# A change to a kernel

A Trainium2 kernel in raw Bass. Each change is traced through the code before it is run; then its result is given, and at the end why.

## The inputs

From the reference program:

~~~python
kernel_name = 'mk_adj_preln_d4_adj_r2_c3cbf2'
~~~

The reference program's inputs, by name, type and shape:

~~~text
x: float32 [64, 128, 256]
adj: float32 [128, 128]
L0_gnn_Wq: float32 [256, 256]
L0_gnn_Wk: float32 [256, 256]
L0_gnn_Wv: float32 [256, 256]
L1_gnn_W: float32 [256, 256]
L1_gnn_a: float32 [512, 1]
L1_gnn_beta: float32 [1]
L2_gnn_weight: float32 [256, 256]
L2_gnn_bias: float32 [256]
L3_gnn_Wq: float32 [256, 256]
L3_gnn_bq: float32 [256]
L3_gnn_Wk: float32 [256, 256]
L3_gnn_bk: float32 [256]
L3_gnn_Wv: float32 [256, 256]
L3_gnn_bv: float32 [256]
L3_gnn_Wo: float32 [256, 256]
L3_gnn_bo: float32 [256]
~~~

## The kernel

This version passes the check below. Parts that the changes do not touch are left out, as marked.

~~~python
from contextlib import ExitStack
import numpy as np
import concourse.bass as bass
from concourse import mybir
F32 = mybir.dt.float32
F32R = mybir.dt.float32r
ALU = mybir.AluOpType
ACT = mybir.ActivationFunctionType
AX_X = mybir.AxisListType.X
def gnn_stack_kernel(nc, x, adj, w):
    GRAPHS, N, D = x.shape
    PAIRS = GRAPHS // 2
    C = D // 128
    HEADS = 8
# ... lines 15 to 17 left out
    ALPHA = 0.2
    QSCALE = float(HD) ** -0.5
    out = w["out"]
    assert N == 128 and C == 2 and HD == 32 and GRAPHS % 2 == 0
    with ExitStack() as ctx:
        def sb(name, shape, dt=F32):
# ... lines 24 to 39 stand in the diff
        mbias = sb("mbias", [128, N])
        wq3 = [sb(f"wq3_{k}", [128, C, D], F32R) for k in range(2)]
        wk3 = [sb(f"wk3_{k}", [128, C, D], F32R) for k in range(2)]
        wv3 = [sb(f"wv3_{k}", [128, C, D], F32R) for k in range(2)]
# ... lines 44 to 47 left out
        stats = sb("stats", [128, 2, 2, 6])
        mv = sb("mv", [128, 2, 2, 2])
        vare = sb("vare", [128, 2, 2])
        nmean = sb("nmean", [128, 2, 2])
        rstd = sb("rstd", [128, 2, 2])
        shift = sb("shift", [128, 2, 2])
        xn = sb("xn", [128, 2, D])
        xn2 = sb("xn2", [128, 2, D])
        hT = sb("hT", [128, C, 2, N])
# ... lines 57 to 64 stand in the diff
        rels = [sb(f"rels{k}", [128, 2, N], F32R) for k in range(2)]
        vals = [oTs[k][:, :, :, :].rearrange("p g c n -> p g (c n)") for k in range(2)]
        norm2 = sb("norm2", [128, 2])
        rnorm = sb("rnorm", [128, 2])
        wide = [sb(f"wide{g}", [128, HEADS, N]) for g in range(2)]
        prob = [sb(f"prob{g}", [128, HEADS, N]) for g in range(2)]
        probT = sb("probT", [128, HEADS, N])
        qT = sb("qT", [128, C, 2, N])
        kT = sb("kT", [128, C, 2, N])
# ... lines 74 to 79 stand in the diff
            return xs[:, bass.ds(2 * p, 2), :]
        def since(n):
            return max(n, 0) if isinstance(n, int) else n
        def moments(dve, p, dve_step, b=0):
            for g in range(2):
                ins = nc.vector.bn_stats(stats[:, b, g, :], x_of(p, g))
            ins.then_inc(dve_step, 1)
        def mean_variance(dve, p, dve_step, b=0):
            dve.wait_ge(dve_step, 1)
            dve.wait_ge(dve_step, 2 * p + 1)
            for g in range(2):
                ins = nc.vector.bn_aggr(mv[:, b, g, :], stats[:, b, g, :])
            ins.then_inc(dve_step, 1)
        def root_argument(dve, p, dve_step, stats_ready, b=0):
            dve.wait_ge(dve_step, 2 * p + 2)
            nc.vector.tensor_scalar(nmean[:, b, :], mv[:, b, :, 0], -1.0, None, ALU.mult)
            nc.vector.tensor_scalar(vare[:, b, :], mv[:, b, :, 1], EPS, None, ALU.add).then_inc(stats_ready, 1)
        def layer_norm_stats(dve, p, dve_step, stats_ready, b=0):
            moments(dve, p, dve_step, b)
            mean_variance(dve, p, dve_step, b)
            root_argument(dve, p, dve_step, stats_ready, b)
        def inverse_root(pool, p, stats_ready, rstd_ready, b=0):
            pool.wait_ge(stats_ready, p + 1)
            nc.gpsimd.tensor_tensor(rstd[:, b, :], vare[:, b, :], mhalf[:, :], ALU.pow).then_inc(rstd_ready, 1)
        def root_and_shift(pool, p, stats_ready, rstd_ready, shift_ready, b=0):
# ... lines 105 to 115 stand in the diff
        hT_flat = hT[:, :, :, :].rearrange("p c g n -> p (c g n)")
        x_first, x_second, x_loaded = sem("l0_x_first"), sem("l0_x_second"), sem("l0_x_loaded")
        xn_ready, tr_done, hT_ready = sem("l0_xn_ready"), sem("l0_tr_done"), sem("l0_hT_ready")
        t_done, tT_ready, v_done, v_ready = sem("l0_t_done"), sem("l0_tT_ready"), sem("l0_v_done"), sem("l0_v_ready")
        rel_done, relm_ready, relsq_ready = sem("l0_rel_done"), sem("l0_relm_ready"), sem("l0_relsq_ready")
        n2_ready, rn_ready = sem("l0_norm2_ready"), sem("l0_rnorm_ready")
        high_ready, low_ready = sem("l0_high_ready"), sem("l0_low_ready")
        stats_ready, rstd_ready = sem("l0_stats_ready"), sem("l0_rstd_ready")
        out_done, x_done, dstep = sem("l0_out_done"), sem("l0_x_done"), sem("l0_dve_step")
        l0_x_done = x_done
        w_high, v_high, relm_high, relm_low = sem("l0_w_high"), sem("l0_v_high"), sem("l0_relm_high"), sem("l0_relm_low")
        qk_loaded, v1_loaded, adj_loaded = sem("c_qk_loaded"), sem("c_v1_loaded"), sem("c_adj_loaded")
        rows_loaded = sem("c_rows_loaded")
        raw_loaded = [sem(f"c_raw_loaded{k}") for k in range(5)]
        c_zeros, c_ident, c_ones, c_mhalf = sem("c_zeros"), sem("c_ident"), sem("c_ones"), sem("c_mhalf")
        m_done, turned, wa_done, adjT_done = sem("c_m_done"), sem("c_turned"), sem("c_wa_done"), sem("c_adjT_done")
        c_high, c_low = sem("c_high"), sem("c_low")
        w1T_ready, deg_step, deg_root, adjn_ready = sem("c_w1T_ready"), sem("c_deg_step"), sem("c_deg_root"), sem("c_adjn_ready")
        FIRST = 4
        HT, MM, WV, W1, WA, AT = bank[0], bank[7], bank[3], bank[4], bank[5], bank[6]
        raw = [sb(f"raw{k}", [128, C, D]) for k in range(5)]
        with ExitStack() as cctx:
            def tmp(name, shape):
                return cctx.enter_context(nc.sbuf_tensor(name, shape, F32))
# ... lines 140 to 147 left out
            with nc.Block() as block:
# ... lines 149 to 201 left out
                def _(dve):
# ... lines 203 to 231 left out
                    dve.wait_ge(rstd_ready, 2)
# ... lines 233 to 235 left out
                    ins.then_inc(xn_ready, 1)
                    layer_norm_stats(dve, 2, dstep, stats_ready)
                    dve.wait_ge(adjT_done, 1)
                    nc.vector.tensor_scalar(nadjT[:, :], AT[:, 0:N], deg[:, 3:4], None, ALU.mult)
                    dve.wait_ge(rows_loaded, 96)
# ... lines 241 to 250 stand in the diff
                    act.dma_start(xs[:, 0:2, :], x[0:2, :, :].rearrange("g n d -> n g d")).then_inc(x_first, 16)
                    act.dma_start(xs[:, 2:2 * FIRST, :], x[2:2 * FIRST, :, :].rearrange("g n d -> n g d")).then_inc(x_second, 16)
                    for k, name in enumerate(("L2_gnn_bias", "L3_gnn_bv", "L3_gnn_bo")):
                        act.dma_start(rows[:, k, :], w[name].rearrange("(o n) -> o n", o=1).to_broadcast([128, D])).then_inc(rows_loaded, 16)
                    act.dma_start(beta[:, :], w["L1_gnn_beta"].rearrange("(o n) -> o n", o=1).to_broadcast([128, 1])).then_inc(rows_loaded, 16)
# ... lines 256 to 259 left out
                    nc.scalar.copy(m_qk[0][:, :, :], as_chunks(MM)).then_inc(c_high, 1)
                    act.wait_ge(tr_done, 1)
                    nc.scalar.activation(hT_high, HT[:, :], ACT.Relu).then_inc(high_ready, 1)
# ... lines 263 to 266 left out
        l1_stats_ready, l1_rstd_ready, l1_shift_ready = sem("l1_stats_ready"), sem("l1_rstd_ready"), sem("l1_shift_ready")
        l1_xn_ready, l1_tr_done, l1_hT_ready, l1_step = sem("l1_xn_ready"), sem("l1_tr_done"), sem("l1_hT_ready"), sem("l1_dve_step")
        l2_stats_ready, l2_rstd_ready, l2_shift_ready = sem("l2_stats_ready"), sem("l2_rstd_ready"), sem("l2_shift_ready")
        l2_xn_ready, l2_yt_done, l2_step = sem("l2_xn_ready"), sem("l2_yt_done"), sem("l2_dve_step")
        l2_high_ready, l2_yt_ready = sem("l2_high_ready"), sem("l2_yt_ready")
        yT_high = [yTs[b][0][:, :, :, :].rearrange("p c g n -> p (c g n)") for b in range(2)]
        yT_low = [yTs[b][1][:, :, :, :].rearrange("p c g n -> p (c g n)") for b in range(2)]
        l3_stats_ready, l3_rstd_ready, l3_step = sem("l3_stats_ready"), sem("l3_rstd_ready"), sem("l3_dve_step")
        l3_xn_ready, l3_tr_done, l3_high_ready, l3_low_ready = sem("l3_xn_ready"), sem("l3_tr_done"), sem("l3_high_ready"), sem("l3_low_ready")
        def relu_norm(act, p, b, dst, shift_ready):
            act.wait_ge(shift_ready, p + 1)
            for g in range(2):
# ... lines 279 to 284 stand in the diff
                for g in range(2):
                    ins = nc.tensor.matmul(ps[:, (2 * c + g) * N:(2 * c + g + 1) * N],
                                           src[:, g, c * 128:(c + 1) * 128], nadjT[:, :], start=True, stop=True)
            return ins
        def node_product(ps_g, weight, g):
            for c in range(C):
                ins = nc.tensor.matmul(ps_g, hT[:, c, g, :], weight[:, c, :], start=(c == 0), stop=(c == C - 1))
            return ins
# ... lines 293 to 306 left out
        HT, TT, VV, RR, NO, OO = bank[0:6]
        with nc.Block() as block:
# ... lines 309 to 316 left out
            def _(pe):
                def turn(p):
                    pe.wait_ge(xn_ready, p + 1)
                    pe.wait_ge(hT_ready, since(p))
                    transposes(HT).then_inc(tr_done, 1)
# ... lines 322 to 354 left out
                def step(p):
                    t_product(p)
                    turn(p + 1)
                    values(p)
                    relation(p)
                    outputs(p - 1)
# ... lines 361 to 373 left out
            def _(act):
# ... lines 375 to 401 left out
                def step(p):
                    copy_t(p)
                    relu_high(p + 1)
                    relu_T(p + 1)
                    copy_v(p)
                    relation_high(p)
                with act.Fori(0, PAIRS // 2 - 1) as j:
# ... lines 409 to 422 stand in the diff
                    pool.wait_ge(relm_ready, p + 1)
                    pool.wait_ge(out_done, since(p))
                    nc.gpsimd.tensor_tensor(relsq[:, :, :], relm[:, :, :], relm[:, :, :], ALU.mult).then_inc(relsq_ready, 1)
                def relation_low(p):
                    pool.wait_ge(relm_high, p + 1)
                    nc.gpsimd.tensor_tensor(rels[1][:, :, :], relm[:, :, :], rels[0][:, :, :].bitcast(F32),
                                            ALU.subtract).then_inc(relm_low, 1)
# ... lines 430 to 435 left out
                def step(p):
                    squares(p)
                    inverse_norm(p - 1)
                    relation_low(p)
                    inverse_root(pool, p + 3, stats_ready, rstd_ready)
                with pool.Fori(0, PAIRS // 2 - 2) as j:
                    step(2 * j + 1)
                    step(2 * j + 2)
                for n, p in enumerate(range(PAIRS - 3, PAIRS)):
# ... lines 445 to 451 stand in the diff
                def statistics(p):
                    if not isinstance(p, int):
                        dve.wait_ge(x_loaded, 16 * (p - FIRST) + 16)
                    layer_norm_stats(dve, p, dstep, stats_ready)
                def normalise(p):
                    dve.wait_ge(rstd_ready, p + 1)
                    dve.wait_ge(tr_done, since(p))
                    for g in range(2):
                        ins = nc.vector.tensor_scalar(xn[:, g, :], x_of(p, g), mv[:, 0, g, 0:1], rstd[:, 0, g:g + 1],
                                                      ALU.subtract, ALU.mult)
                    ins.then_inc(xn_ready, 1)
# ... lines 463 to 466 left out
                def mask(p):
                    dve.wait_ge(rel_done, p + 1)
                    dve.wait_ge(relsq_ready, since(p))
                    dve.wait_ge(relm_low, since(p))
                    nc.vector.tensor_tensor(relm[:, :, :], RR[:, 0:2 * N].rearrange("p (g n) -> p g n", g=2),
                                            adj_pair, ALU.mult).then_inc(relm_ready, 1)
# ... lines 473 to 493 left out
                def step(p):
                    low_part(p + 1)
                    mask(p)
                    normalise(p + 2)
                    low_v(p)
                    copy_norm2(p - 1)
                    statistics(p + 3)
                    update(p - 1)
# ... lines 502 to 504 left out
                for n, p in enumerate(range(PAIRS - 3, PAIRS)):
# ... lines 506 to 512 left out
                    if n < 2:
                        layer_norm_stats(dve, n, l1_step, l1_stats_ready, n % 2)
                    update(p - 1)
                dve.wait_ge(l1_xn_ready, 1)
                layer_norm_stats(dve, 2, l1_step, l1_stats_ready)
                copy_norm2(PAIRS - 1)
# ... lines 519 to 766 stand in the diff
            l2_x_done = x_done
# ... lines 768 to 774 stand in the diff
                    pe.wait_ge(yt_ready, since(p - 1))
                    gather_nodes(pe, YT[b], p, xnb[b], xn_ready).then_inc(yt_done, 1)
                def outputs(p, b):
                    pe.wait_ge(yt_ready, p + 1)
                    pe.wait_ge(x_done, since(p - 1))
                    for g in range(2):
# ... lines 781 to 792 stand in the diff
                        outputs(4 * j + i - 1, (i + 1) % 2)
                pe.wait_ge(l3_xn_ready, 1)
                transposes(TQ).then_inc(l3_tr_done, 1)
                outputs(PAIRS - 1, 1)
            @block.scalar
            def _(act):
                def normalise(p, b):
                    act.wait_ge(yt_done, since(p - 1))
                    relu_norm(act, p, b, xnb[b], shift_ready).then_inc(xn_ready, 1)
# ... lines 802 to 813 left out
                nc.scalar.activation(hT_high, TQ[:, :], ACT.Relu).then_inc(l3_high_ready, 1)
            @block.gpsimd
            def _(pool):
                def add_bias(p):
                    pool.wait_ge(xn_ready, p + 1)
# ... lines 819 to 825 stand in the diff
                        root_and_shift(pool, 4 * j + i, stats_ready, rstd_ready, shift_ready, i % 2)
                        add_bias(4 * j + i - 2)
                inverse_root(pool, 0, l3_stats_ready, l3_rstd_ready)
# ... lines 829 to 832 left out
            def _(dve):
                def low_part(p, b):
                    dve.wait_ge(high_ready, p + 1)
                    nc.vector.tensor_tensor(yT_low[b], YT[b][:, :], yT_high[b].bitcast(F32), ALU.subtract).then_inc(yt_ready, 1)
                def update(p, b):
                    dve.wait_ge(out_done, p + 1)
                    dve.wait_ge(bias_done, p + 1)
                    nc.vector.tensor_tensor(x_pair(p), OO[b][:, :].rearrange("p (g d) -> p g d", g=2), x_pair(p),
                                            ALU.add).then_inc(x_done, 1)
                def step(p, b, first=False, norms=True):
                    if norms:
                        dve.wait_ge(xn_ready, p + 2)
                        moments(dve, p + 3, dstep, 1 - b)
                    if not first:
                        low_part(p, b)
                    if norms:
                        mean_variance(dve, p + 3, dstep, 1 - b)
                    if not first:
# ... lines 851 to 857 stand in the diff
                step(3, 1)
                with dve.Fori(1, PAIRS // 4 - 1) as j:
                    for i in range(4):
                        step(4 * j + i, i % 2)
                for p in range(PAIRS - 4, PAIRS):
                    step(p, p % 2, norms=p + 3 < PAIRS)
                    if p == PAIRS - 3:
                        dve.wait_ge(xn_ready, PAIRS - 1)
# ... lines 866 to 879 left out
            xn_ready, tr_done, dstep = l3_xn_ready, l3_tr_done, l3_step
# ... lines 881 to 883 left out
            nmax_ready, exp_done, rinv_ready = sem("l3_nmax_ready"), sem("l3_exp_done"), sem("l3_rinv_ready")
            prob_ready, pt_done, pt_ready = sem("l3_prob_ready"), sem("l3_pt_done"), sem("l3_pt_ready")
            o_done, o_ready, y_done, x_done = sem("l3_o_done"), sem("l3_o_ready"), sem("l3_y_done"), sem("l3_x_done")
            stats_ready, rstd_ready = l3_stats_ready, l3_rstd_ready
            bias_done, stored = sem("l3_bias_done"), sem("l3_stored")
            SS, PT, OT, TQ = bank[0:4], bank[4:6], bank[6], bank[7]
            VV, YY = PT
            KK = SS[3]
            nmax = [small[:, 8 * g:8 * g + 8] for g in range(2)]
# ... lines 893 to 896 left out
                def turn(p):
                    pe.wait_ge(xn_ready, p + 1)
                    pe.wait_ge(q_ready, since(p))
                    transposes(TQ).then_inc(tr_done, 1)
# ... lines 901 to 1000 left out
                def copy_pT(t, half):
                    act.wait_ge(pt_done, 2 * t + half + 1)
                    act.wait_ge(o_done, since(t))
                    nc.scalar.copy(probT[:, 4 * half:4 * half + 4, :].rearrange("p r n -> p (r n)"),
                                   PT[half][:, :]).then_inc(pt_ready, 1)
# ... lines 1006 to 1066 left out
                def normalise(p):
                    dve.wait_ge(rstd_ready, p + 1)
                    dve.wait_ge(tr_done, since(p))
                    for g in range(2):
                        ins = nc.vector.tensor_scalar(xn[:, g, :], x_of(p, g), mv[:, 0, g, 0:1], rstd[:, 0, g:g + 1],
                                                      ALU.subtract, ALU.mult)
                    ins.then_inc(xn_ready, 1)
# ... lines 1074 to 1091 left out
                def inverse(t, g, half):
                    dve.wait_ge(exp_done, 2 * t + half + 1)
                    nc.vector.reciprocal(rinv[g][:, 4 * half:4 * half + 4],
                                         rsum[g][:, 4 * half:4 * half + 4]).then_inc(rinv_ready, 1)
# ... lines 1096 to 1174 left out
~~~

## The check

Each version is built for the chip and then run in the instruction-level simulator with its race detector on. The run must end, and the outputs must be finite and agree with the reference within bounds. A version can fail by a data race, a semaphore race, a deadlock, NaN or inf, wrong values, a read of memory that it has not written, or a refusal by the build. The simulator fills memory that was never written with NaN and refuses most reads of bytes that still belong to an earlier tile.

## Change 1, to the kernel above

~~~diff
--- before.py
+++ after.py
@@ -24,16 +24,17 @@
             return ctx.enter_context(nc.sbuf_tensor(name, shape, dt))
         def sem(name):
             return ctx.enter_context(nc.semaphore(name))
-        bank = [ctx.enter_context(nc.psum_tensor(f"bank{i}", [128, 512], F32)) for i in range(8)]
+        banks = ctx.enter_context(nc.psum_tensor("bank", [128, 8, 512], F32))
+        bank = [banks[:, i, :] for i in range(8)]
         xs = sb("xs", [128, GRAPHS, D])
         ident = sb("ident", [128, 128])
         ones = sb("ones", [128, 128])
         adj_sb = sb("adj_sb", [128, N])
         m_qk = [sb(f"m_qk{k}", [128, C, D], F32R) for k in range(2)]
         wv0T = [sb(f"wv0T{k}", [128, C, D], F32R) for k in range(2)]
-        w1 = sb("w1", [128, C, D + 1])
-        wa2 = sb("wa2", [128, C, N])
+        w1 = sb("w1", [128, C, D + 2])
         beta = sb("beta", [128, 1])
+        beta_ident = sb("beta_ident", [128, N])
         nadjT = sb("nadjT", [128, N])
         w2 = [sb(f"w2_{k}", [128, C, D], F32R) for k in range(2)]
         rows = sb("rows", [128, 3, D])
@@ -57,8 +58,15 @@
         hTs = [sb(f"hTs{k}", [128, C, 2, N], F32R) for k in range(2)]
         yTs = [[sb(f"yTs{b}{k}", [128, C, 2, N], F32R) for k in range(2)] for b in range(2)]
         tT = sb("tT", [128, C, 2, N])
-        val = sb("val", [128, 2, D + 1])
-        val1 = sb("val1", [128, 2, D + 1])
+        valb = [sb(f"val{b}", [128, 2, D + 2]) for b in range(4)]
+        val = valb[0]
+        sum_e = sb("sum_e", [128, 2, N])
+        leaky_e = sb("leaky_e", [128, 2, N])
+        masked_e = sb("masked_e", [128, 2, N])
+        exp_e = sb("exp_e", [128, 2, N])
+        att = sb("att", [128, 2, N])
+        attT = sb("attT", [128, 2, N])
+        exp_u = sb("exp_u", [128, 2, D])
         relm = sb("relm", [128, 2, N])
         oTs = [sb(f"oTs{k}", [128, 2, C, N], F32R) for k in range(2)]
         relsq = sb("relsq", [128, 2, N])
@@ -74,6 +82,7 @@
         small = sb("small", [128, 64])
         adj_pair = adj_sb[:, :].unsqueeze(1).to_broadcast([128, 2, N])
         mbias_pair = mbias[:, :].unsqueeze(1).to_broadcast([128, 2, N])
+        xnb = [xn, xn2]
         def x_of(p, g):
             return xs[:, bass.ds(2 * p + g, 1), :].rearrange("p a d -> p (a d)")
         def x_pair(p):
@@ -105,11 +114,11 @@
             inverse_root(pool, p, stats_ready, rstd_ready, b)
             pool.wait_ge(rstd_ready, p + 1)
             nc.gpsimd.tensor_tensor(shift[:, b, :], nmean[:, b, :], rstd[:, b, :], ALU.mult).then_inc(shift_ready, 1)
-        def transposes(pe_ps):
+        def transposes(pe_ps, src=xn):
             for c in range(C):
                 for g in range(2):
                     ins = nc.tensor.transpose(pe_ps[:, c * 2 * N + g * N:c * 2 * N + (g + 1) * N],
-                                              xn[:, g, c * 128:(c + 1) * 128], ident[:, :])
+                                              src[:, g, c * 128:(c + 1) * 128], ident[:, :])
             return ins
         hT_high = hTs[0][:, :, :, :].rearrange("p c g n -> p (c g n)")
         hT_low = hTs[1][:, :, :, :].rearrange("p c g n -> p (c g n)")
@@ -241,10 +250,10 @@
                     nc.vector.tensor_scalar(bq[:, :], bq[:, :], QSCALE, None, ALU.mult)
                     dve.wait_ge(c_ones, 1)
                     dve.wait_ge(wa_done, 1)
-                    nc.vector.tensor_copy(w1[:, :, D:D + 1], WA[:, 0:2 * C:2].unsqueeze(2))
-                    for c in range(C):
-                        ins = nc.vector.tensor_scalar(wa2[:, c, :], ones[:, :], WA[:, 2 * c + 1:2 * c + 2], None, ALU.mult)
-                    ins.then_inc(c_low, 1)
+                    nc.vector.tensor_copy(w1[:, :, D:D + 2], WA[:, 0:2 * C].rearrange("p (c k) -> p c k", k=2))
+                    dve.wait_ge(c_ident, 1)
+                    nc.vector.tensor_scalar(beta_ident[:, :], ident[:, :], beta[:, 0:1], None, ALU.mult)
+                    nc.vector.tensor_scalar(rows[:, 0, :], rows[:, 0, :], -1.0, None, ALU.add).then_inc(c_low, 1)
                     dve.wait_ge(c_low, 1)
                 @block.scalar
                 def _(act):
@@ -279,6 +288,12 @@
                 ins = nc.scalar.activation(dst[:, g, :], x_of(p, g), ACT.Relu, bias=shift[:, b, g:g + 1],
                                            scale=rstd[:, b, g:g + 1])
             return ins
+        def centre(pool, p, b):
+            pool.wait_ge(l1_rstd_ready, p + 1)
+            for g in range(2):
+                ins = nc.gpsimd.tensor_scalar(xnb[b][:, g, :], xs[:, 2 * p + g, :], nmean[:, b, g:g + 1],
+                                              rstd[:, b, g:g + 1], ALU.add, ALU.mult)
+            ins.then_inc(l1_xn_ready, 1)
         def gather_nodes(pe, ps, p, src, xn_ready):
             pe.wait_ge(xn_ready, p + 1)
             for c in range(C):
@@ -409,14 +424,11 @@
                     step(2 * j + 1)
                     step(2 * j + 2)
                 copy_t(PAIRS - 1)
-                act.wait_ge(tr_done, PAIRS)
-                relu_norm(act, 0, 0, xn, l1_shift_ready).then_inc(l1_xn_ready, 1)
                 copy_v(PAIRS - 1)
                 relation_high(PAIRS - 1)
                 act.wait_ge(l1_tr_done, 1)
                 act.wait_ge(rel_done, PAIRS)
-                nc.scalar.copy(hT_flat, HT[:, :]).then_inc(l1_hT_ready, 1)
-                relu_norm(act, 1, 1, xn, l1_shift_ready).then_inc(l1_xn_ready, 1)
+                nc.scalar.activation(hT_flat, HT[:, :], ACT.Relu).then_inc(l1_hT_ready, 1)
             @block.gpsimd
             def _(pool):
                 def squares(p):
@@ -445,7 +457,11 @@
                     squares(p)
                     inverse_norm(p - 1)
                     relation_low(p)
-                    root_and_shift(pool, n, l1_stats_ready, l1_rstd_ready, l1_shift_ready, n % 2)
+                    if n > 0:
+                        inverse_root(pool, n - 1, l1_stats_ready, l1_rstd_ready, (n - 1) % 2)
+                        if n == 1:
+                            pool.wait_ge(tr_done, PAIRS)
+                        centre(pool, n - 1, (n - 1) % 2)
                 inverse_norm(PAIRS - 1)
             @block.vector
             def _(dve):
@@ -519,248 +535,217 @@
                 update(PAIRS - 1)
             xn_ready, tr_done, hT_ready, dstep = l1_xn_ready, l1_tr_done, l1_hT_ready, l1_step
             h_done, val_ready, e_done = sem("l1_h_done"), sem("l1_val_ready"), sem("l1_e_done")
-            e_ready, em_ready, nmax_ready = sem("l1_e_ready"), sem("l1_em_ready"), sem("l1_nmax_ready")
-            prob_ready, pt_done, pt_ready, att_done = sem("l1_prob_ready"), sem("l1_pt_done"), sem("l1_pt_ready"), sem("l1_att_done")
-            l1_pt_ready = pt_ready
-            rinv_ready, bh_ready, u_ready, umin_ready = sem("l1_rinv_ready"), sem("l1_bh_ready"), sem("l1_u_ready"), sem("l1_umin_ready")
-            eu_ready, elu_ready, x_done = sem("l1_eu_ready"), sem("l1_elu_ready"), sem("l1_x_done")
-            l1_x_done = x_done
-            leaky_ready = sem("l1_leaky_ready")
-            stats_ready, rstd_ready, shift_ready = l1_stats_ready, l1_rstd_ready, l1_shift_ready
-            HT, HG, PT, EE, UU = bank[0], (bank[1], bank[2]), bank[3], bank[4], bank[5]
-            valb = [val, val1]
-            bh = [wide[b][:, 0:4, :].rearrange("p a n -> p (a n)").rearrange("p (g d) -> p g d", g=2) for b in range(2)]
-            u_sb = wide[0][:, 4:8, :].rearrange("p a n -> p (a n)")
-            umin = wide[1][:, 4:8, :].rearrange("p a n -> p (a n)")
-            eu = prob[0][:, 0:4, :].rearrange("p a n -> p (a n)")
-            elu = prob[0][:, 4:8, :].rearrange("p a n -> p (a n)")
-            e_sb, em, p1, p1T = (prob[1][:, 2 * k:2 * k + 2, :] for k in range(4))
-            el = tT[:, 1, :, :]
+            e_ready, leaky_ready, em_ready, nmax_ready = sem("l1_e_ready"), sem("l1_leaky_ready"), sem("l1_em_ready"), sem("l1_nmax_ready")
+            exp_ready, rinv_ready, prob_ready = sem("l1_exp_ready"), sem("l1_rinv_ready"), sem("l1_prob_ready")
+            pt_done, pt_ready, att_done = sem("l1_pt_done"), sem("l1_pt_ready"), sem("l1_att_done")
+            eu_ready, clip_ready, added, x_done = sem("l1_eu_ready"), sem("l1_clip_ready"), sem("l1_added"), sem("l1_x_done")
+            l1_pt_ready, l1_x_done = pt_ready, x_done
+            stats_ready, rstd_ready = l1_stats_ready, l1_rstd_ready
+            HT, HG, PT, EE, UU = bank[0], banks[:, 1:3, :], bank[3], bank[4], bank[5:7]
             nmax, rsum, rinv = small[:, 0:2], small[:, 2:4], small[:, 4:6]
+            def attend(p, b):
+                nc.tensor.wait_ge(pt_ready, p + 1)
+                nc.tensor.wait_ge(x_done, since(p - 1))
+                for g in range(2):
+                    ins = nc.tensor.matmul(UU[b % 2][:, g * D:(g + 1) * D], attT[:, g, :], valb[b][:, g, 0:D], start=True, stop=True)
+                ins.then_inc(att_done, 1)
             @block.tensor
             def _(pe):
-                def turn(p):
-                    pe.wait_ge(xn_ready, p + 1)
-                    transposes(HT).then_inc(tr_done, 1)
                 def product(p):
                     pe.wait_ge(hT_ready, p + 1)
                     pe.wait_ge(val_ready, since(p))
                     for g in range(2):
-                        ins = node_product(HG[g][:, 0:D + 1], w1, g)
+                        ins = node_product(HG[:, g, 0:D + 2], w1, g)
                     ins.then_inc(h_done, 1)
+                def turn(p, b):
+                    pe.wait_ge(xn_ready, p + 1)
+                    transposes(HT, xnb[b]).then_inc(tr_done, 1)
+                def spread(p, b):
+                    pe.wait_ge(val_ready, p + 1)
+                    pe.wait_ge(e_ready, since(p))
+                    for g in range(2):
+                        ins = nc.tensor.transpose(EE[:, g * N:(g + 1) * N],
+                                                  valb[b][:, g, D + 1:D + 2].to_broadcast([128, N]), ident[:, :])
+                    ins.then_inc(e_done, 1)
                 def turn_prob(p):
                     pe.wait_ge(prob_ready, p + 1)
-                    pe.wait_ge(pt_ready, since(p))
-                    for g in range(2):
-                        ins = nc.tensor.transpose(PT[:, g * N:(g + 1) * N], p1[:, g, :], ident[:, :])
+                    for g in range(2):
+                        ins = nc.tensor.transpose(PT[:, g * N:(g + 1) * N], att[:, g, :], ident[:, :])
                     ins.then_inc(pt_done, 1)
-                def spread(p):
-                    pe.wait_ge(e_ready, since(p))
-                    for c in range(C):
-                        ins = nc.tensor.matmul(EE[:, 0:2 * N], wa2[:, c, :], hT[:, c, :, :].rearrange("p g n -> p (g n)"),
-                                               start=(c == 0), stop=(c == C - 1))
-                    ins.then_inc(e_done, 1)
-                def attend(p, b):
-                    pe.wait_ge(pt_ready, p + 1)
-                    pe.wait_ge(u_ready, since(p))
-                    for g in range(2):
-                        ins = nc.tensor.matmul(UU[:, g * D:(g + 1) * D], p1T[:, g, :], valb[b][:, g, 0:D], start=True, stop=True)
-                    ins.then_inc(att_done, 1)
-                def step(p, b, first=False, last=False, before=None):
+                def step(p, b):
                     product(p)
-                    if not first:
+                    if isinstance(p, int) and p == PAIRS - 1:
+                        gather_nodes(pe, HT, 0, xn, l2_xn_ready).then_inc(l2_yt_done, 1)
+                    else:
+                        turn(p + 1, (b + 1) % 2)
+                    if not (isinstance(p, int) and p < 2):
+                        attend(p - 2, (b + 2) % 4)
+                    spread(p, b)
+                    if not (isinstance(p, int) and p < 1):
                         turn_prob(p - 1)
-                    if before is not None:
-                        pe.wait_ge(before, PAIRS)
-                    spread(p)
-                    if not last:
-                        turn(p + 1)
-                    else:
-                        gather_nodes(pe, HT, 0, xn, l2_xn_ready).then_inc(l2_yt_done, 1)
-                    if not first:
-                        attend(p - 1, 1 - b)
-                step(0, 0, first=True, before=l0_x_done)
-                step(1, 1)
-                with pe.Fori(0, PAIRS // 4 - 1) as j:
+                pe.wait_ge(l0_x_done, PAIRS)
+                for p in range(4):
+                    step(p, p)
+                with pe.Fori(1, PAIRS // 4 - 1) as j:
                     for i in range(4):
-                        step(4 * j + 2 + i, i % 2)
-                step(PAIRS - 2, 0)
-                step(PAIRS - 1, 1, last=True)
+                        step(4 * j + i, i)
+                for p in range(PAIRS - 4, PAIRS):
+                    step(p, p % 4)
+                pe.wait_ge(val_ready, PAIRS)
+                gather_nodes(pe, bank[1], 1, xn2, l2_xn_ready).then_inc(l2_yt_done, 1)
+                attend(PAIRS - 2, (PAIRS - 2) % 4)
                 turn_prob(PAIRS - 1)
-                pe.wait_ge(val_ready, PAIRS)
-                gather_nodes(pe, HG[0], 1, xn2, l2_xn_ready).then_inc(l2_yt_done, 1)
-                attend(PAIRS - 1, 1)
             @block.scalar
             def _(act):
-                def normalise(p, b):
-                    act.wait_ge(tr_done, since(p))
-                    relu_norm(act, p, b, xn, shift_ready).then_inc(xn_ready, 1)
+                def copy_h(p, b):
+                    act.wait_ge(h_done, p + 1)
+                    act.wait_ge(att_done, since(p - 3))
+                    nc.scalar.copy(valb[b][:, :, :], HG[:, :, 0:D + 2]).then_inc(val_ready, 1)
                 def copy_hT(p):
                     act.wait_ge(tr_done, p + 1)
-                    act.wait_ge(e_done, since(p))
-                    nc.scalar.copy(hT_flat, HT[:, :]).then_inc(hT_ready, 1)
-                def copy_h(p, b):
-                    act.wait_ge(h_done, p + 1)
-                    act.wait_ge(att_done, since(p - 1))
-                    act.wait_ge(bh_ready, since(p - 1))
-                    for g in range(2):
-                        ins = nc.scalar.copy(valb[b][:, g, :], HG[g][:, 0:D + 1])
-                    ins.then_inc(val_ready, 1)
+                    nc.scalar.activation(hT_flat, HT[:, :], ACT.Relu).then_inc(hT_ready, 1)
                 def add_s1(p, b):
                     act.wait_ge(e_done, p + 1)
                     act.wait_ge(leaky_ready, since(p))
                     act.wait_ge(val_ready, p + 1)
                     for g in range(2):
-                        ins = nc.scalar.activation(e_sb[:, g, :], EE[:, g * N:(g + 1) * N], ACT.Identity,
+                        ins = nc.scalar.activation(sum_e[:, g, :], EE[:, g * N:(g + 1) * N], ACT.Identity,
                                                    bias=valb[b][:, g, D:D + 1])
                     ins.then_inc(e_ready, 1)
                 def softmax_exp(p):
                     act.wait_ge(nmax_ready, p + 1)
-                    act.wait_ge(pt_done, since(p))
-                    act.wait_ge(rinv_ready, since(p))
-                    for g in range(2):
-                        ins = nc.scalar.activation(p1[:, g, :], em[:, g, :], ACT.Exp, bias=nmax[:, g:g + 1],
+                    act.wait_ge(prob_ready, since(p))
+                    for g in range(2):
+                        ins = nc.scalar.activation(exp_e[:, g, :], masked_e[:, g, :], ACT.Exp, bias=nmax[:, g:g + 1],
                                                    accum_out=rsum[:, g:g + 1])
-                    ins.then_inc(prob_ready, 1)
-                def elu_exp(p):
-                    act.wait_ge(umin_ready, p + 1)
-                    act.wait_ge(elu_ready, since(p))
-                    nc.scalar.activation(eu, umin, ACT.Exp).then_inc(eu_ready, 1)
-                def step(p, b, lag=2, last=False, norms=True):
+                    ins.then_inc(exp_ready, 1)
+                def copy_pT(p):
+                    act.wait_ge(pt_done, p + 1)
+                    act.wait_ge(att_done, since(p))
+                    nc.scalar.copy(attT[:, :, :], PT[:, 0:2 * N].rearrange("p (g n) -> p g n", g=2)).then_inc(pt_ready, 1)
+                def elu_exp(p, b):
+                    act.wait_ge(att_done, p + 1)
+                    act.wait_ge(added, since(p))
+                    nc.scalar.activation(exp_u[:, :, :].rearrange("p g d -> p (g d)"), UU[b % 2][:, :], ACT.Exp).then_inc(eu_ready, 1)
+                def step(p, b):
+                    if not (isinstance(p, int) and p < 1):
+                        softmax_exp(p - 1)
                     copy_h(p, b)
-                    if lag >= 2:
-                        elu_exp(p - 2)
+                    if not (isinstance(p, int) and p == PAIRS - 1):
+                        copy_hT(p + 1)
+                    if isinstance(p, int) and p >= PAIRS - 2:
+                        q = p + 2 - PAIRS
+                        act.wait_ge(tr_done, PAIRS - 1 + q)
+                        relu_norm(act, q, q, xnb[q], l2_shift_ready).then_inc(l2_xn_ready, 1)
+                    if not (isinstance(p, int) and p < 2):
+                        elu_exp(p - 2, b)
                     add_s1(p, b)
-                    if not last:
-                        copy_hT(p + 1)
-                    if norms:
-                        normalise(p + 2, b)
-                    elif not last:
-                        act.wait_ge(tr_done, PAIRS)
-                        relu_norm(act, 0, 0, xn, l2_shift_ready).then_inc(l2_xn_ready, 1)
-                    else:
-                        relu_norm(act, 1, 1, xn2, l2_shift_ready).then_inc(l2_xn_ready, 1)
-                    softmax_exp(p)
-                step(0, 0, lag=0)
-                step(1, 1, lag=1)
-                step(2, 0)
-                step(3, 1)
+                    if not (isinstance(p, int) and p < 1):
+                        copy_pT(p - 1)
+                for p in range(4):
+                    step(p, p)
                 with act.Fori(1, PAIRS // 4 - 1) as j:
                     for i in range(4):
-                        step(4 * j + i, i % 2)
-                step(PAIRS - 4, 0)
-                step(PAIRS - 3, 1)
-                step(PAIRS - 2, 0, norms=False)
-                step(PAIRS - 1, 1, last=True, norms=False)
-                elu_exp(PAIRS - 2)
+                        step(4 * j + i, i)
+                for p in range(PAIRS - 4, PAIRS):
+                    step(p, p % 4)
+                softmax_exp(PAIRS - 1)
                 act.wait_ge(l2_yt_done, 1)
                 nc.scalar.copy(yT_high[0], HT[:, :]).then_inc(l2_high_ready, 1)
+                elu_exp(PAIRS - 2, PAIRS - 2)
                 act.wait_ge(l2_yt_done, 2)
-                nc.scalar.copy(yT_high[1], HG[0][:, :]).then_inc(l2_high_ready, 1)
+                nc.scalar.copy(yT_high[1], bank[1][:, :]).then_inc(l2_high_ready, 1)
+                copy_pT(PAIRS - 1)
                 relu_norm(act, 2, 0, xn, l2_shift_ready).then_inc(l2_xn_ready, 1)
-                elu_exp(PAIRS - 1)
+                elu_exp(PAIRS - 1, PAIRS - 1)
             @block.gpsimd
             def _(pool):
-                def beta_h(p, b):
-                    pool.wait_ge(val_ready, p + 1)
-                    pool.wait_ge(u_ready, since(p - 1))
-                    nc.gpsimd.tensor_tensor(bh[b], valb[b][:, :, 0:D], beta[:, :].unsqueeze(2).to_broadcast([128, 2, D]), ALU.mult).then_inc(bh_ready, 1)
                 def add(p):
-                    pool.wait_ge(elu_ready, p + 1)
-                    nc.gpsimd.tensor_tensor(x_pair(p), x_pair(p), elu.rearrange("p (g d) -> p g d", g=2),
-                                            ALU.add).then_inc(x_done, 1)
-                def step(p, b, lag=2, norms=True):
-                    beta_h(p, b)
-                    if norms:
-                        root_and_shift(pool, p + 3, stats_ready, rstd_ready, shift_ready, 1 - b)
+                    pool.wait_ge(eu_ready, p + 1)
+                    nc.gpsimd.tensor_scalar(exp_u[:, :, :], exp_u[:, :, :], 1.0, 0.0, ALU.min, ALU.max).then_inc(clip_ready, 1)
+                    pool.wait_ge(clip_ready, p + 1)
+                    nc.gpsimd.tensor_tensor(x_pair(p), x_pair(p), exp_u[:, :, :], ALU.add).then_inc(added, 1)
+                for p in range(PAIRS + 1):
+                    if p >= 3:
+                        add(p - 3)
+                    if p + 2 < PAIRS:
+                        inverse_root(pool, p + 2, stats_ready, rstd_ready, p % 2)
+                        pool.wait_ge(tr_done, p + 1)
+                        centre(pool, p + 2, p % 2)
                     else:
-                        root_and_shift(pool, p + 3 - PAIRS, l2_stats_ready, l2_rstd_ready, l2_shift_ready, 1 - b)
-                    if lag >= 2:
-                        add(p - 2)
-                step(0, 0, lag=0)
-                step(1, 1, lag=1)
-                step(2, 0)
-                step(3, 1)
-                with pool.Fori(1, PAIRS // 4 - 1) as j:
-                    for i in range(4):
-                        step(4 * j + i, i % 2)
-                for p in range(PAIRS - 4, PAIRS):
-                    step(p, p % 2, norms=p + 3 < PAIRS)
+                        root_and_shift(pool, p + 2 - PAIRS, l2_stats_ready, l2_rstd_ready, l2_shift_ready, p % 2)
                 add(PAIRS - 2)
+                root_and_shift(pool, 3, l2_stats_ready, l2_rstd_ready, l2_shift_ready, 1)
                 add(PAIRS - 1)
             @block.vector
             def _(dve):
-                def copy_pT(p):
-                    dve.wait_ge(pt_done, p + 1)
-                    dve.wait_ge(att_done, since(p))
-                    nc.vector.tensor_copy(p1T, PT[:, 0:2 * N].rearrange("p (g n) -> p g n", g=2)).then_inc(pt_ready, 1)
+                def mask_max(p):
+                    dve.wait_ge(e_ready, p + 1)
+                    nc.vector.scalar_tensor_tensor(leaky_e[:, :, :], sum_e[:, :, :], ALPHA, sum_e[:, :, :], ALU.mult,
+                                                   ALU.max).then_inc(leaky_ready, 1)
+                    dve.wait_ge(leaky_ready, p + 1)
+                    dve.wait_ge(exp_ready, since(p))
+                    nc.vector.tensor_tensor(masked_e[:, :, :], leaky_e[:, :, :], adj_pair, ALU.mult).then_inc(em_ready, 1)
+                    dve.wait_ge(em_ready, p + 1)
+                    nc.vector.tensor_reduce(nmax, masked_e[:, :, :], AX_X, ALU.max, negate=True).then_inc(nmax_ready, 1)
+                def inverse(p):
+                    dve.wait_ge(exp_ready, p + 1)
                     nc.vector.reciprocal(rinv, rsum).then_inc(rinv_ready, 1)
-                def elu_max(p):
-                    dve.wait_ge(eu_ready, p + 1)
-                    dve.wait_ge(x_done, since(p))
-                    nc.vector.scalar_tensor_tensor(elu, eu, -1.0, u_sb, ALU.add, ALU.max).then_inc(elu_ready, 1)
-                def leaky(p):
-                    dve.wait_ge(e_ready, p + 1)
-                    nc.vector.scalar_tensor_tensor(el, e_sb, ALPHA, e_sb, ALU.mult, ALU.max).then_inc(leaky_ready, 1)
-                def mask(p):
-                    dve.wait_ge(leaky_ready, p + 1)
-                    dve.wait_ge(prob_ready, since(p))
-                    nc.vector.tensor_tensor(em, el, adj_pair, ALU.mult).then_inc(em_ready, 1)
-                def maximum(p):
-                    dve.wait_ge(em_ready, p + 1)
-                    nc.vector.tensor_reduce(nmax, em, AX_X, ALU.max, negate=True).then_inc(nmax_ready, 1)
-                def gather(p, b):
-                    dve.wait_ge(att_done, p + 1)
-                    dve.wait_ge(bh_ready, p + 1)
+                def attention(p):
                     dve.wait_ge(rinv_ready, p + 1)
-                    dve.wait_ge(elu_ready, since(p))
-                    for g in range(2):
-                        ins = nc.vector.scalar_tensor_tensor(u_sb[:, g * D:(g + 1) * D], UU[:, g * D:(g + 1) * D],
-                                                             rinv[:, g:g + 1], bh[b][:, g, :], ALU.mult, ALU.add)
-                    ins.then_inc(u_ready, 1)
-                    dve.wait_ge(u_ready, p + 1)
-                    dve.wait_ge(eu_ready, since(p))
-                    nc.vector.tensor_scalar(umin, u_sb, 0.0, None, ALU.min).then_inc(umin_ready, 1)
-                def step(p, b, lag=2, norms=True, last=False):
-                    if lag >= 2:
-                        gather(p - 2, b)
-                    if norms:
+                    dve.wait_ge(pt_done, since(p))
+                    for g in range(2):
+                        ins = nc.vector.scalar_tensor_tensor(att[:, g, :], exp_e[:, g, :], rinv[:, g:g + 1], beta_ident[:, :],
+                                                             ALU.mult, ALU.add)
+                    ins.then_inc(prob_ready, 1)
+                def elu(p, b):
+                    dve.wait_ge(added, p + 1)
+                    nc.vector.scalar_tensor_tensor(x_pair(p), UU[b % 2][:, :].rearrange("p (g d) -> p g d", g=2), 0.0, x_pair(p),
+                                                   ALU.max, ALU.add).then_inc(x_done, 1)
+                def step(p, b):
+                    stats = True
+                    if isinstance(p, int) and p + 3 >= PAIRS:
+                        ahead, step_sem, ready_sem = p + 3 - PAIRS, l2_step, l2_stats_ready
+                        stats = ahead < 3
+                        freed, when = (xn_ready, p + 2) if ahead < 2 else (l2_xn_ready, 1)
+                    else:
                         ahead, step_sem, ready_sem = p + 3, dstep, stats_ready
-                        dve.wait_ge(xn_ready, p + 2)
-                    else:
-                        ahead, step_sem, ready_sem = p + 3 - PAIRS, l2_step, l2_stats_ready
-                        if last:
-                            dve.wait_ge(l2_xn_ready, 1)
-                        else:
-                            dve.wait_ge(xn_ready, p + 2)
-                    moments(dve, ahead, step_sem, 1 - b)
-                    if lag >= 1:
-                        copy_pT(p - 1)
-                    if lag >= 2:
-                        elu_max(p - 2)
-                    leaky(p)
-                    mean_variance(dve, ahead, step_sem, 1 - b)
-                    mask(p)
-                    root_argument(dve, ahead, step_sem, ready_sem, 1 - b)
-                    maximum(p)
-                step(0, 0, lag=0)
-                step(1, 1, lag=1)
-                step(2, 0)
-                step(3, 1)
+                        freed, when = xn_ready, p + 2
+                    first = isinstance(p, int) and p < 1
+                    if not first:
+                        mask_max(p - 1)
+                    if stats:
+                        dve.wait_ge(freed, when)
+                        moments(dve, ahead, step_sem, (b + 1) % 2)
+                    if not first:
+                        inverse(p - 1)
+                    if stats:
+                        mean_variance(dve, ahead, step_sem, (b + 1) % 2)
+                    if not first:
+                        attention(p - 1)
+                    if stats:
+                        root_argument(dve, ahead, step_sem, ready_sem, (b + 1) % 2)
+                    if not (isinstance(p, int) and p < 3):
+                        elu(p - 3, (b + 1) % 4)
+                for p in range(4):
+                    step(p, p)
                 with dve.Fori(1, PAIRS // 4 - 1) as j:
                     for i in range(4):
-                        step(4 * j + i, i % 2)
+                        step(4 * j + i, i)
                 for p in range(PAIRS - 4, PAIRS):
-                    step(p, p % 2, norms=p + 3 < PAIRS, last=p == PAIRS - 1)
-                gather(PAIRS - 2, 0)
-                copy_pT(PAIRS - 1)
-                elu_max(PAIRS - 2)
+                    step(p, p % 4)
+                mask_max(PAIRS - 1)
+                inverse(PAIRS - 1)
                 dve.wait_ge(l2_high_ready, 1)
                 nc.vector.tensor_tensor(yT_low[0], HT[:, :], yT_high[0].bitcast(F32), ALU.subtract).then_inc(l2_yt_ready, 1)
-                gather(PAIRS - 1, 1)
+                attention(PAIRS - 1)
+                elu(PAIRS - 3, PAIRS - 3)
                 dve.wait_ge(l2_high_ready, 2)
-                nc.vector.tensor_tensor(yT_low[1], HG[0][:, :], yT_high[1].bitcast(F32), ALU.subtract).then_inc(l2_yt_ready, 1)
-                elu_max(PAIRS - 1)
+                nc.vector.tensor_tensor(yT_low[1], bank[1][:, :], yT_high[1].bitcast(F32), ALU.subtract).then_inc(l2_yt_ready, 1)
+                dve.wait_ge(l2_xn_ready, 2)
+                layer_norm_stats(dve, 3, l2_step, l2_stats_ready, 1)
+                elu(PAIRS - 2, PAIRS - 2)
+                elu(PAIRS - 1, PAIRS - 1)
             xn_ready, yt_done, dstep = l2_xn_ready, l2_yt_done, l2_step
             yt_ready, out_done = l2_yt_ready, sem("l2_out_done")
             bias_done, x_done = sem("l2_bias_done"), sem("l2_x_done")
@@ -768,7 +753,6 @@
             stats_ready, rstd_ready, shift_ready = l2_stats_ready, l2_rstd_ready, l2_shift_ready
             high_ready = l2_high_ready
             YT, OO, TQ = bank[0:2], bank[2:4], bank[7]
-            xnb = [xn, xn2]
             @block.tensor
             def _(pe):
                 def gather(p, b):
@@ -781,12 +765,11 @@
                         ins = split_product(OO[b][:, g * D:(g + 1) * D], lambda k, c: yTs[b][k][:, c, g, :],
                                             lambda k, c: w2[k][:, c, :])
                     ins.then_inc(out_done, 1)
-                pe.wait_ge(val_ready, PAIRS)
-                pe.wait_ge(l1_pt_ready, PAIRS)
-                for p in range(1, 4):
-                    if p > 1:
-                        gather(p, p % 2)
-                    outputs(p - 1, (p - 1) % 2)
+                outputs(0, 0)
+                attend(PAIRS - 1, (PAIRS - 1) % 4)
+                for p in range(1, 3):
+                    gather(p + 1, (p + 1) % 2)
+                    outputs(p, p % 2)
                 with pe.Fori(1, PAIRS // 4) as j:
                     for i in range(4):
                         gather(4 * j + i, i % 2)
@@ -819,7 +802,6 @@
                     nc.gpsimd.tensor_tensor(x_pair(p), x_pair(p), rows[:, 0:1, :].to_broadcast([128, 2, D]),
                                             ALU.add).then_inc(bias_done, 1)
                 add_bias(0)
-                root_and_shift(pool, 3, stats_ready, rstd_ready, shift_ready, 1)
                 add_bias(1)
                 with pool.Fori(1, PAIRS // 4) as j:
                     for i in range(4):
@@ -851,7 +833,6 @@
                         update(p - 2, b)
                     if norms:
                         root_argument(dve, p + 3, dstep, stats_ready, 1 - b)
-                step(0, 0, first=True)
                 dve.wait_ge(l1_x_done, PAIRS)
                 step(1, 1, first=True)
                 step(2, 0)
~~~

### Trace

1. The hunks in order.
- PSUM: eight `bank{i}` tensors become one `banks` tensor with views.
- SBUF: `w1` goes to D+2 and `wa2` is dropped. `beta_ident`, four `valb`, `sum_e`, `leaky_e`, `masked_e`, `exp_e`, `att`, `attT` and `exp_u` are added. `xnb` moves up and `transposes` takes `src`.
- Constants: `w1` gets both attention columns, `beta_ident` = beta·I, and `rows[:, 0]` loses 1.
- `centre` on Pool replaces the ACT normalisation for layer 1. The layer 0 tails of ACT and Pool change to match.
- Layer 1 is rewritten: HG on banks 1-2, PT on 3, EE on 4, UU on 5-6, with new semaphores and a shared `attend`.
- Layer 2: PE calls `outputs(0, 0)`, then `attend(PAIRS - 1, ...)`. The Pool root of pair 3 and DVE `step(0, 0)` move into layer 1.

2. Algebra. Does the missing -1 of ELU spoil anything? `exp_u` is clipped to at most 1, and DVE adds max(u,0). So x is high by 1 everywhere after layer 1. Layer norm removes a constant, and `rows[:, 0, :] ... -1.0` is added in layer 2's `add_bias`, which restores it. beta·h comes from `att = exp_e*rinv + beta_ident`, transposed and multiplied by `val`; this is correct. WA columns (c, k) map to D and D+1, matching the former even and odd picks. The values hold.

3. `spread`: column D+1 is broadcast along the free dimension and transposed, so EE[n,m] = s2[m]. The bytes come from `copy_h`, and `val_ready` p+1 is waited on. EE reuse is held by `e_ready` p. The source uses a zero step in the free dimension only and dim 0 stays partitions, as the Trainium skill requires.

4. `centre` handoff. Pair 0: `pool.wait_ge(tr_done, PAIRS)` frees `xn` after the last layer 0 transpose. Pair 2 at Pool trip 0 waits `tr_done` 1, so turn(0) has read `xn`. A middle trip p=8 writes pair 10 into buffer 0 after `tr_done` 9, turn(8). Statistics buffers: DVE step 8 writes pair 11 into buffer 1 after `xn_ready` 10, i.e. centre(9). All closed.

5. PT lost its `pt_ready` wait in `turn_prob`. Is PT overwritten early? Step p runs `attend(p-2)` first, with `wait_ge(pt_ready, p-1)`, meaning copy_pT(p-2) has read PT, and only then turn_prob(p-1). For step 1 there is no earlier content from layer 1, and `l0_x_done` PAIRS stands before it. Closed.

6. `valb` ring: copy_h(8) writes slot 0 after `att_done` 5, which is attend(4), the last reader of slot 0. UU: attend(8) waits `x_done` 7, elu(6), the same bank. `exp_u`: elu_exp(p) waits `added` p. These hold while `x_done` is the layer 1 semaphore.

7. Steady-state cycle check at p=8. ACT softmax_exp(7) needs mask_max(7), which needs add_s1(7) from ACT step 7. PE turn(9) needs centre(9), from Pool trip 7, which needs `tr_done` 8 from PE step 6. DVE elu(5) needs `added` 6, from Pool trip 8, which needs elu_exp(5) from ACT step 7. PE attend(6) needs elu(4) from DVE step 7. No cycle.

8. Layer 1 tail. DVE step PAIRS-1 waits `l2_xn_ready` 1, given by ACT in step PAIRS-2 after `l2_shift_ready` 1 (Pool trip PAIRS-2, statistics from DVE step PAIRS-3). PE then gathers into bank 1 after `val_ready` PAIRS, attends PAIRS-2, and turns PAIRS-1. DVE attention(PAIRS-1) waits only for `l2_high_ready` 1 besides its inputs. copy_pT(PAIRS-1) then gives `pt_ready` PAIRS. This proceeds.

9. The final ACT `elu_exp(PAIRS - 1, ...)` waits `att_done` PAIRS, but the increment is in the layer 2 PE function. Is there a barrier between? The layer headings stand at the indentation inside the single `with nc.Block() as block:` opened for layer 0, so each engine runs on into its layer 2 code. No barrier is printed there.

10. Which semaphore does that last call wait on? `attend` is defined in the body of `gnn_stack_kernel`, with `nc.tensor.wait_ge(x_done, since(p - 1))`. `x_done` is a free name looked up at call time. Calls in layer 1's PE function find `sem("l1_x_done")`. Before layer 2's PE function comes `bias_done, x_done = sem("l2_bias_done"), sem("l2_x_done")`, an assignment in that same function scope. So `attend(PAIRS - 1, (PAIRS - 1) % 4)` there emits a wait on l2_x_done ≥ PAIRS-2.

11. Could the decorated functions be traced late, so that the names differ? Layer 0 names such as `xn_ready` and `dstep` are rebound for layers 1, 2 and 3, and nested functions use them. The passing code works only if each body is traced at its decorator. Aliases such as `l0_x_done` and `l1_x_done` exist for that reason. Immediate tracing gives exactly the lookup of step 10. `pt_ready` and `att_done` are not rebound in the printed layer 2 headings, so only `x_done` goes wrong.

12. Can l2_x_done reach PAIRS-2? Its increment is in layer 2 `update(p)`, which starts `dve.wait_ge(out_done, p + 1)`. PE has issued only `outputs(0, 0)` before the attend, so `out_done` is at most 1 and l2_x_done at most 1. The loops from PAIRS-4 to PAIRS plus `Fori(1, PAIRS // 4 - 1)` imply at least 8 pairs, so at least 6 is needed. PE's outputs(1) stands behind the attend in its own queue.

13. DVE in fact stops sooner: elu(PAIRS-1) waits `added` PAIRS, Pool waits `eu_ready` PAIRS, and ACT waits `att_done` PAIRS, whose increment sits behind PE's blocked wait. l2_x_done stays 0. The cycle is PE → DVE → Pool → ACT → PE on every schedule.

14. Remaining places. The merged PSUM tensor is still 8 × 2 KiB, and each matmul output of 258 fp32 stays in one bank. SBUF growth is roughly 12 KiB; a full total cannot be formed with the allocation lines left out. `c_low` keeps a single increment. The hidden layer 0 PE lines that emit the first layer 1 turn cannot be checked for their HT wait.

15. Weighing. The certain fault is the late-bound `x_done` in the layer 2 call of `attend`, which asks for at least 6 where 0 is reachable. A space refusal or an HT race at the layer 0 exit is only possible. The forecast is a hang at the start of layer 2.

Verdict before the run: it deadlocks (chance of passing: 4 in 100).

### Result

The version deadlocked.

~~~text
DeadlockException: Deadlock detected!
simulate(): machine quiescent with 16 timeline(s) still parked — deadlock:
  Core 0: PE waits for DVE, DVE waits for PL, PL waits for ACT, ACT waits for PE.
  The program has branches, so an instruction said to be still to come may never run.
  Core 0: PE is stuck at I-2362 (Matmult, kernel.py:550): l2_x_done (Sem190) is 0 and must be >= 30. DVE I-2770 (TensorTensor, kernel.py:822) would add 1, but comes 17 instructions after I-2343, where DVE is stuck; 11 more instructions would add to it.
  Core 0: DVE is stuck at I-2343 (TensorScalarPtr, kernel.py:703): l1_added (Sem186) is 31 and must be >= 32. PL I-1896 (TensorTensor, kernel.py:667) would add 1, but comes 1 instruction after I-1894, where PL is stuck.
  Core 0: PL is stuck at I-1894 (TensorScalarPtr, kernel.py:665): l1_eu_ready (Sem184) is 31 and must be >= 32. ACT I-1570 (Activation, kernel.py:629) would add 1, but comes 1 instruction after I-1569, where ACT is stuck.
  Core 0: ACT is stuck at I-1569 (EventSemaphore, just before kernel.
~~~

## Trying a fix

Step 10 found this fault: with 32 pairs, PE's `l2_x_done` wait for 30 is `attend(PAIRS - 1, ...)` reading the rebound `x_done`; DVE, PL and ACT merely wait behind it. The helper must name `l1_x_done`; its other rebindable names, `pt_ready`, `att_done` and `UU`, remain layer 1's there.

~~~diff
--- before.py
+++ after.py
@@ -546,5 +546,5 @@
             def attend(p, b):
                 nc.tensor.wait_ge(pt_ready, p + 1)
-                nc.tensor.wait_ge(x_done, since(p - 1))
+                nc.tensor.wait_ge(l1_x_done, since(p - 1))
                 for g in range(2):
                     ins = nc.tensor.matmul(UU[b % 2][:, g * D:(g + 1) * D], attT[:, g, :], valb[b][:, g, 0:D], start=True, stop=True)
~~~

`l1_x_done` is bound before `attend` and never rebound in print. DVE is stuck at `elu(PAIRS - 1)`, behind `elu(PAIRS - 2)`, so the needed count of 30 is already passed and the last attend can issue, freeing ACT, Pool and DVE. No count or space changes. Layers 2 and 3 now run on the new entry order and reused banks for the first time; a fault in left-out lines is possible but unlikely. Chance of passing: 84 in 100.

The patched version passed the check.

The run confirms the forecast: the circle is gone, the check passes, and nothing the deadlock could have hidden showed; the patched version was not run on a chip. The patch cures the fault and takes back no part of the change. No hunk of the change was tested alone.

## Why change 1 failed

The deciding rule is Python's call-time lookup of a free name; the printed code shows the rebinding, and the message names the semaphore so found. In the first kernel, `attend` did not read `x_done`: it waited on `pt_ready` and `u_ready`, and was defined and called inside the layer 1 PE body, before the names were rebound for layer 2.

A chip would hang too (not run): the wait cannot be met, which the Trainium skill's page "Debugging Trainium Hangs" lists as a usual cause.

The trace in hindsight. The forecast was right. Step 10 decided it, and steps 12 and 13 gave the circle that the message prints.

Step 8 has a false phrase: attention(PAIRS-1) "waits only for `l2_high_ready` 1 besides its inputs". `attention` also has `dve.wait_ge(pt_done, since(p))`, here 31, which guards `att`; PE meets it in step 31, so the conclusion stands.

Step 14 rested on left-out lines for the space total and the HT wait. The build accepted the space, and the patched version, with the same buffers and PE entry, ran with no race reported.

To carry over. When a helper that reads semaphores as free names is shared between layers that rebind those names, resolve each name at every call site, and check that the semaphore so found is the one meant to guard the access and that it can reach the count at that place in the queue.
